# A change to a kernel

A Trainium2 kernel in Tile for eight cores. Each change is traced through the code before it is run; then its result is given, and at the end why.

## The inputs

From the reference program:

~~~python
kernel_name = 'mk_cond_resid_d4_seqx_r2_d6897f'
~~~

The reference program's inputs, by name, type and shape, before any split over the cores:

~~~text
x: bfloat16 [32, 128, 2048]
cond_128: bfloat16 [32, 128]
fside_S_0: bfloat16 [128]
L0_cond_weight: bfloat16 [128, 32, 9]
L0_cond_c_weight: bfloat16 [128, 128]
L1_cond_W0: bfloat16 [128, 128]
L1_cond_b0: bfloat16 [128]
L1_cond_W1: bfloat16 [128, 128]
L1_cond_b1: bfloat16 [128]
L1_cond_W2: bfloat16 [128, 8]
L1_cond_b2: bfloat16 [8]
L1_cond_weight: bfloat16 [8, 128, 128, 1]
L1_cond_bias_k: bfloat16 [8, 128]
L2_cond_weight: bfloat16 [128, 32, 9]
L2_cond_c_weight: bfloat16 [128, 128]
L3_cond_W0: bfloat16 [128, 128]
L3_cond_b0: bfloat16 [128]
L3_cond_W1: bfloat16 [128, 128]
L3_cond_b1: bfloat16 [128]
L3_cond_W2: bfloat16 [128, 8]
L3_cond_b2: bfloat16 [8]
L3_cond_weight: bfloat16 [8, 128, 128, 1]
L3_cond_bias_k: bfloat16 [8, 128]
~~~

## The kernel

This version passes the check below.

~~~python
import math
from concourse import mybir
from concourse.libnrt import PhysicalAddress, logical_to_physical_core_id
from concourse.masks import make_identity
from concourse.replica_groups import get_dma_mask_from_physical
ALL = ("core_a", "core_b", "hbm")
ET = mybir.EngineType
ACT = mybir.ActivationFunctionType
OP = mybir.AluOpType
BF = mybir.dt.bfloat16
F32 = mybir.dt.float32
P, L, K, NS, NE = 128, 2048, 9, 4, 8
PAD = 4
def input_shard_spec():
    return {"x": (ALL, None, None), "cond_128": (ALL, None)}
def rep(ap, n):
    return ap.unsqueeze(1).broadcast_to([ap.shape[0], n, ap.shape[1]])
def kernel(tc, ins, outs):
    nc = tc.nc
    out = outs[0]
    H = 64
    N = 256
    U = 2 * N
    NU = L // U
    with (
        tc.sbuf_pool(name="const", bufs=1) as cp,
        tc.sbuf_pool(name="work", bufs=2) as wp,
        tc.psum_pool(name="psum", bufs=8) as pp,
    ):
        def ps():
            return pp.tile([P, 512], F32, name="ps", tag="ps")
        def sb(shape, dt, name):
            return cp.tile(shape, dt, name=name)
        condT = sb([P, NS], BF, "condT")
        W0, W1, W2, b0, b1, b2, Wn, bkz, wn, cw = ({} for _ in range(10))
        for l in (1, 3):
            W0[l] = sb([P, P], BF, f"W0_{l}")
            W1[l] = sb([P, P], BF, f"W1_{l}")
            W2[l] = sb([P, NE], BF, f"W2_{l}")
            b0[l] = sb([P, 1], BF, f"b0_{l}")
            b1[l] = sb([P, 1], BF, f"b1_{l}")
            b2[l] = sb([P, NE], BF, f"b2_{l}")
            Wn[l] = sb([P, 8, P], BF, f"Wn_{l}")
            bkz[l] = sb([P, P], BF, f"bkz_{l}")
        for l in (0, 2):
            wn[l] = sb([P, 32 * K], BF, f"wn_{l}")
            cw[l] = sb([P, P], BF, f"cw_{l}")
        fs = sb([P, 1], BF, "fs")
        xs = [sb([P, L + 2 * PAD], BF, f"x{s}") for s in range(NS)]
        x2 = [sb([P, L + 2 * PAD], BF, f"x2_{s}") for s in range(2)]
        mine = [t[:, PAD : PAD + L] for t in xs]
        xin = ins["x"]
        def col(ap):
            return ap.unsqueeze(1)
        def xload(q, s, a, b):
            q.dma_start(out=xs[s][:, PAD + a : PAD + b], in_=xin[s, :, a:b])
        def wl(q, l, name, t):
            src = ins[f"L{l}_cond_{name}"]
            if name in ("W0", "W1", "W2"):
                q.dma_start(out=t[l][:], in_=src[:, :])
            elif name in ("b0", "b1"):
                q.dma_start(out=t[l][:], in_=col(src[:]))
            elif name == "b2":
                q.dma_start(out=t[l][0:1, :], in_=src[:].unsqueeze(0))
            elif name == "weight":
                q.dma_start(out=t[l][:].rearrange("p a i -> p (a i)"), in_=src[:, :, :, :].rearrange("k (h a) i u -> (k h) (a i u)", a=8))
            else:
                q.dma_start(out=t[l][:].rearrange("(k r) o -> k r o", r=16)[:, 0, :], in_=src[:, :])
        with tc.manual_schedule(engines={ET.PE, ET.Activation, ET.DVE, ET.Pool, ET.SP}):
            sy, ac, po = nc.sync, nc.scalar, nc.gpsimd
            zero = sb([P, 512], BF, "zero")
            nc.vector.memset(zero[:], 0.0)
            for l in (1, 3):
                nc.vector.memset(b2[l][:], 0.0)
            warm = sb([P, 1], BF, "warm")
            ones = sb([P, P], BF, "ones")
            nc.vector.memset(ones[:], 1.0)
            ones16 = sb([P, P], BF, "ones16")
            nc.vector.memset(ones16[:], 1.0 / 16)
            sy.dma_start(out=condT[:], in_=ins["cond_128"][:, :].rearrange("b d -> d b"))
            wl(sy, 1, "W0", W0)
            wl(sy, 1, "b0", b0)
            wl(sy, 1, "W1", W1)
            wl(sy, 1, "W2", W2)
            sy.dma_start(out=wn[0][:], in_=ins["L0_cond_weight"][:, :, :].rearrange("o c k -> o (c k)"))
            wl(sy, 1, "weight", Wn)
            xload(sy, 0, 0, 520)
            xload(sy, 0, 520, 1032)
            wl(sy, 3, "W0", W0)
            wl(sy, 3, "b0", b0)
            wl(sy, 3, "W1", W1)
            wl(sy, 3, "W2", W2)
            xload(sy, 0, 1032, L)
            sy.dma_start(out=wn[2][:], in_=ins["L2_cond_weight"][:, :, :].rearrange("o c k -> o (c k)"))
            wl(sy, 3, "weight", Wn)
            for s in (1, 2, 3):
                xload(sy, s, 0, L)
            ac.activation(out=warm[:], in_=zero[:, 0:1], func=ACT.Gelu)
            wl(po, 1, "b1", b1)
            wl(po, 1, "b2", b2)
            ident = sb([P, P], BF, "ident")
            po.memset(ident[:], 0.0)
            po.affine_select(out=ident[:], in_=ident[:], compare_op=OP.not_equal, fill=1.0, base=0, pattern=[[-1, P]], channel_multiplier=1)
            po.dma_start(out=cw[0][:], in_=ins["L0_cond_c_weight"][:, :])
            po.dma_start(out=fs[:], in_=col(ins["fside_S_0"][:]))
            po.memset(bkz[1][:], 0.0)
            wl(po, 1, "bias_k", bkz)
            wl(po, 3, "b1", b1)
            wl(po, 3, "b2", b2)
            po.memset(bkz[3][:], 0.0)
            po.dma_start(out=cw[2][:], in_=ins["L2_cond_c_weight"][:, :])
            wl(po, 3, "bias_k", bkz)
            for t in xs + x2:
                nc.vector.memset(t[:, 0:PAD], 0.0)
                nc.vector.memset(t[:, L + PAD : L + 2 * PAD], 0.0)
            maskh = sb([P, 2], F32, "maskh")
            nc.vector.reduce_sum(out=maskh[:], in_=ident[:].rearrange("p (a h c) -> p h a c", h=2, c=32), axis=mybir.AxisListType.XY)
            pat16 = sb([P, 16], F32, "pat16")
            nc.vector.reduce_sum(out=pat16[:], in_=ident[:].rearrange("p (k r) -> p r k", r=16), axis=mybir.AxisListType.X)
            nc.vector.tensor_scalar(out=pat16[:], in0=pat16[:], scalar1=2.0, scalar2=None, op0=OP.mult)
            identR = sb([P, 2, P], BF, "identR")
            nc.vector.tensor_copy(
                out=identR[:].rearrange("p g (j c) -> p g j c", c=H),
                in_=ident[:].rearrange("p (g c) -> p g c", c=H).unsqueeze(2).broadcast_to([P, 2, 2, H]),
            )
            D, pw = {}, {}
            def conv_weights(l, ts, engs):
                if l not in D:
                    D[l] = sb([P, K, 2, 32], BF, f"D{l}")
                p = ps()
                wv = wn[l][:].rearrange("o (c k) -> o k c", k=K)
                for i, t in enumerate(ts):
                    for g in range(4):
                        r = slice(32 * g, 32 * g + 32)
                        nc.tensor.matmul(p[r, 32 * i : 32 * i + 32], lhsT=wv[:, t, :], rhs=ident[:, r], start=True, stop=t != PAD)
                    if t == PAD:
                        for g in range(4):
                            r = slice(32 * g, 32 * g + 32)
                            nc.tensor.matmul(p[r, 32 * i : 32 * i + 32], lhsT=ident[:, r], rhs=ident[:, r], start=False, stop=True)
                src = p[:, 0 : 32 * len(ts)].rearrange("p (t o) -> p t o", o=32)
                for h, eng in enumerate(engs):
                    o = D[l][:, ts[0] : ts[-1] + 1, h, :]
                    if eng is ac:
                        ac.activation(out=o, in_=src, func=ACT.Copy, scale=maskh[:, h : h + 1])
                    else:
                        eng.tensor_scalar(out=o, in0=src, scalar1=maskh[:, h : h + 1], scalar2=None, op0=OP.mult)
            cb = {}
            def conv_bias_mm(l):
                p = ps()
                nc.tensor.matmul(p[:, 0:P], lhsT=cw[l][:], rhs=ident[:], start=True, stop=True)
                t = sb([P, P], BF, f"cwT{l}")
                ac.copy(out=t[:], in_=p[:, 0:P])
                return t
            def conv_bias(l, t):
                p = ps()
                nc.tensor.matmul(p[:, 0:NS], lhsT=t[:], rhs=condT[:], start=True, stop=True)
                cb[l] = sb([P, NS], BF, f"cb{l}")
                ac.activation(out=cb[l][:], in_=p[:, 0:NS], func=ACT.Identity, bias=fs[:])
            hid, attp, sel, epart = {}, {}, {}, {}
            rs, W2rep, b2rep = {}, {}, {}
            def mlp0(l):
                p = ps()
                nc.tensor.matmul(p[:, 0:NS], lhsT=W0[l][:], rhs=condT[:], start=True, stop=True)
                hid[l, 0] = sb([P, NS], BF, f"h0_{l}")
                ac.activation(out=hid[l, 0][:], in_=p[:, 0:NS], func=ACT.Gelu, bias=b0[l][:])
            def mlp1(l):
                p = ps()
                nc.tensor.matmul(p[:, 0:NS], lhsT=W1[l][:], rhs=hid[l, 0][:], start=True, stop=True)
                hid[l, 1] = sb([P, NS], BF, f"h1_{l}")
                ac.activation(out=hid[l, 1][:], in_=p[:, 0:NS], func=ACT.Gelu, bias=b1[l][:])
            def rep16(l):
                for d, t, nm in ((W2rep, W2, "W2rep"), (b2rep, b2, "b2rep")):
                    d[l] = sb([P, P], BF, f"{nm}{l}")
                    nc.vector.tensor_copy(out=d[l][:].rearrange("p (k h) -> p k h", h=16), in_=t[l][:].unsqueeze(2).broadcast_to([P, NE, 16]))
            def mlp2(l):
                p, pz = ps(), ps()
                nc.tensor.matmul(p[:, 0 : NS * NE], lhsT=ones[:], rhs=rep(b2[l][:], NS), start=True, stop=False)
                for n in range(NS):
                    nc.tensor.matmul(p[:, n * NE : (n + 1) * NE], lhsT=hid[l, 1][:, n : n + 1].broadcast_to([P, P]), rhs=W2[l][:], start=False, stop=n == NS - 1)
                nc.tensor.matmul(pz[:, 0:NS], lhsT=W2rep[l][:], rhs=hid[l, 1][:], start=True, stop=False)
                nc.tensor.matmul(pz[:, 0:NS], lhsT=b2rep[l][:], rhs=ones[:, 0:NS], start=False, stop=True)
                mx = sb([P, NS], F32, f"mx_{l}")
                nc.vector.reduce_max(out=mx[:], in_=p[:, 0 : NS * NE].rearrange("p (n k) -> p n k", n=NS), axis=mybir.AxisListType.X)
                z = sb([P, NS], F32, f"z_{l}")
                nc.vector.tensor_sub(out=z[:], in0=pz[:, 0:NS], in1=mx[:])
                ac.activation(out=z[:], in_=z[:], func=ACT.Tanh, scale=0.5)
                nc.vector.tensor_scalar(out=z[:], in0=z[:], scalar1=-1.0, scalar2=1.0, op0=OP.mult, op1=OP.add)
                nc.vector.reciprocal(out=z[:], in_=z[:])
                sel[l] = sb([P, NS, 16], BF, f"sel_{l}")
                nc.vector.scalar_tensor_tensor(out=sel[l][:], in0=z[:].unsqueeze(2).broadcast_to([P, NS, 16]), scalar=-0.5, in1=rep(pat16[:], NS), op0=OP.add, op1=OP.mult)
                epart[l] = sb([P, NS], BF, f"ep_{l}")
                nc.vector.tensor_scalar(out=epart[l][:], in0=z[:], scalar1=-0.5, scalar2=2.0, op0=OP.add, op1=OP.mult)
            pa, AT, AW, aggb = {}, {}, {}, {}
            def agg_mm(l):
                pa[l] = ps()
                pS = ps()
                AT[l] = sb([P, NS, P], BF, f"AT{l}")
                for a in range(8):
                    nc.tensor.matmul(pa[l][:, 64 * a : 64 * a + 64], lhsT=Wn[l][:, a, :], rhs=sel[l][:], start=True, stop=True)
                nc.tensor.matmul(pS[:, 0:NS], lhsT=ones16[:], rhs=epart[l][:], start=True, stop=True)
                rs[l] = sb([P, NS], F32, f"rs_{l}")
                nc.vector.reciprocal(out=rs[l][:], in_=pS[:, 0:NS])
            def agg_evac(l, ss):
                for s in ss:
                    src = pa[l][:].rearrange("p (a n h) -> p n h a", a=8, n=NS)[:, s]
                    nc.vector.scalar_tensor_tensor(
                        out=AT[l][:, s, :].rearrange("p (h a) -> p h a", a=8),
                        in0=src,
                        scalar=rs[l][:, s : s + 1],
                        in1=ident[:].rearrange("p (h a) -> p h a", a=8),
                        op0=OP.mult,
                        op1=OP.add,
                    )
            def agg_att(l):
                attp[l] = sb([P, NS], BF, f"attp_{l}")
                nc.vector.tensor_mul(out=attp[l][:], in0=epart[l][:], in1=rs[l][:])
            def agg_rep(l, ss):
                a, n = ss[0], len(ss)
                banks = [ps(), ps()]
                w = sb([P, 2, n, P], BF, f"AW{l}_{a}")
                for g in range(2):
                    nc.tensor.matmul(banks[g][:, 0 : n * P], lhsT=identR[:, g, :], rhs=AT[l][:, a : a + n, :], start=True, stop=True)
                ac.copy(out=w[:, 0], in_=banks[0][:, 0 : n * P])
                nc.vector.tensor_copy(out=w[:, 1], in_=banks[1][:, 0 : n * P])
                for i, s in enumerate(ss):
                    AW[l, s] = w[:, :, i, :]
            def agg_bias(l, ss):
                a, n = ss[0], len(ss)
                p = ps()
                nc.tensor.matmul(p[:, 0:n], lhsT=bkz[l][:], rhs=attp[l][:, a : a + n], start=True, stop=False)
                for i, s in enumerate(ss):
                    nc.tensor.matmul(p[:, i : i + 1], lhsT=AT[l][:, s, :], rhs=cb[l - 1][:, s : s + 1], start=False, stop=i == n - 1)
                t = sb([P, n], F32, f"aggb{l}_{a}")
                nc.vector.tensor_copy(out=t[:], in_=p[:, 0:n])
                for i, s in enumerate(ss):
                    aggb[l, s] = t[:, i : i + 1]
            y = {}
            def conv_mm(l, q, ts=range(K)):
                s, u = divmod(q, NU)
                if 0 in ts:
                    y[l, q] = [ps(), ps()]
                banks = y[l, q]
                src = xs[s] if l == 0 else x2[s % 2]
                for t in ts:
                    for g in range(2):
                        r = slice(H * g, H * g + H)
                        for j in range(2):
                            c = u * U + j * N + t
                            nc.tensor.matmul(banks[g][H * j : H * j + H, 0:N], lhsT=D[l][r, t, :, :].rearrange("p h o -> p (h o)"), rhs=src[r, c : c + N], start=t == 0, stop=t == K - 1)
            def conv_evac(l, q):
                banks = y[l, q]
                t = wp.tile([P, 2, N], BF, name=f"y{l}", bufs=4)
                ac.copy(out=t[:, 0, :], in_=banks[0][:, 0:N])
                nc.vector.tensor_copy(out=t[:, 1, :], in_=banks[1][:, 0:N])
                y[l, q] = t
            def conv(l, q):
                conv_mm(l, q)
                conv_evac(l, q)
            def mix(l, q):
                s, u = divmod(q, NU)
                t = y.pop((l - 1, q))
                banks = [ps(), ps()]
                for g in range(2):
                    for j in range(2):
                        r = slice(H * j, H * j + H)
                        for h in range(2):
                            o = slice(H * h, H * h + H)
                            nc.tensor.matmul(banks[j][o, 0:N], lhsT=AW[l, s][r, g, o], rhs=t[r, g, :], start=g == 0, stop=g == 1)
                dst = x2[s % 2][:, PAD + u * U : PAD + u * U + U] if l == 1 else mine[s][:, u * U : u * U + U]
                ac.activation(out=dst[:, 0:N], in_=banks[0][:, 0:N], func=ACT.Identity, bias=aggb[l, s])
                nc.vector.tensor_scalar(out=dst[:, N:U], in0=banks[1][:, 0:N], scalar1=aggb[l, s], scalar2=None, op0=OP.add)
            rest = list(range(1, NS))
            def warm_up(n, w):
                p = ps()
                for _ in range(n):
                    nc.tensor.matmul(p[:, 0:w], lhsT=zero[:, 0:P], rhs=zero[:, 0:w], start=True, stop=True)
            warm_up(5, 512)
            mlp0(1)
            warm_up(1, 256)
            mlp1(1)
            rep16(1)
            mlp2(1)
            conv_weights(0, range(0, 4), (ac, ac))
            conv_weights(0, range(4, 9), (ac, ac))
            conv_mm(0, 0, range(0, 4))
            agg_mm(1)
            agg_evac(1, [0])
            conv_mm(0, 0, range(4, 9))
            conv_evac(0, 0)
            agg_rep(1, [0])
            cwT0 = conv_bias_mm(0)
            mlp0(3)
            rep16(3)
            conv_mm(0, 1, range(0, 5))
            conv_bias(0, cwT0)
            mlp1(3)
            conv_mm(0, 1, range(5, 9))
            conv_evac(0, 1)
            agg_att(1)
            agg_bias(1, [0])
            mix(1, 0)
            mlp2(3)
            conv_weights(2, range(9), (ac, ac))
            mix(1, 1)
            conv(0, 2)
            agg_mm(3)
            agg_evac(3, [0])
            conv_mm(2, 0)
            conv_evac(2, 0)
            agg_rep(3, [0])
            cwT2 = conv_bias_mm(2)
            mix(1, 2)
            conv_bias(2, cwT2)
            agg_att(3)
            conv_mm(0, 3)
            agg_bias(3, [0])
            mix(3, 0)
            conv_evac(0, 3)
            nq = NS * NU
            for q in range(1, nq):
                if q + 3 < nq:
                    conv(0, q + 3)
                conv(2, q)
                if q > 1:
                    mix(3, q - 1)
                if q == 1:
                    agg_evac(1, rest)
                    agg_rep(1, rest)
                    agg_bias(1, rest)
                if q + 2 < nq:
                    mix(1, q + 2)
                if q == 2:
                    agg_evac(3, rest)
                if q == 3:
                    agg_rep(3, rest)
                    agg_bias(3, rest)
            mix(3, nq - 1)
        pieces = [(s, c, 512) for s in range(NS) for c in range(0, L, 512)]
        recv = cp.tile([P, NS, 7, L], BF, name="recv")
        outv = out[:, :, :].rearrange("(r s) c l -> s c r l", r=8)
        sets = ((1, 2, 3), (4, 5, 6, 7))
        with tc.collective(replica_groups=[list(range(8))], shared_outs=[recv[:]], sems=2 * len(pieces)) as cc:
            for arm in tc.SwitchCoreId(engines=[ET.Pool, ET.SP], n=128):
                rank = arm.logical % 8
                base = arm.logical - rank
                phys = [logical_to_physical_core_id(base + r, 0) for r in range(8)]
                inc = [bin(get_dma_mask_from_physical(phys[r], phys[0])).count("1") for r in range(8)]
                if rank == 0:
                    cc.wait_entry_barrier(synchronizes=[recv[:]])
                    for i, (s, c, w) in enumerate(pieces):
                        sl = slice(c, c + w)
                        nc.sync.dma_start(out=outv[s, :, 0, sl], in_=mine[s][:, sl])
                        for k, rs in enumerate(sets):
                            a, b = rs[0], rs[-1] + 1
                            cc.wait_inc(cc.sems[2 * i + k], sum(inc[r] for r in rs), acquire=[recv[:, s, a - 1 : b - 1, sl]])
                            nc.sync.dma_start(out=outv[s, :, a:b, sl], in_=recv[:, s, a - 1 : b - 1, sl])
                else:
                    k = 0 if rank in sets[0] else 1
                    tgt = PhysicalAddress.from_phys(phys[0])
                    mask = get_dma_mask_from_physical(arm.pa.phys, phys[0])
                    for i, (s, c, w) in enumerate(pieces):
                        sl = slice(c, c + w)
                        cc.remote_dma(recv[:, s, rank - 1, sl], mine[s][:, sl], remote_sem=cc.sems[2 * i + k], pid=tgt.pnc, routing_id=tgt.rid, dma_engine_mask=mask)
~~~

## The check

Each version is built for the chip and then run in the instruction-level simulator with its race detector on. The run must end, and the outputs must be finite and agree with the reference within bounds. A version can fail by a data race, a semaphore race, a deadlock, NaN or inf, wrong values, a read of memory that it has not written, or a refusal by the build. The simulator fills memory that was never written with NaN and refuses most reads of bytes that still belong to an earlier tile. Tile gives a tile its slot at its first write; tiles of one tag take their slots in the order in which the code first writes them, while other ready work may be reordered; a deadlock over slots is found when the kernel is built. The race detector takes semaphore waits and drains, with what follows from them, as order. Queue order serves between TensorE's matmuls and transposes, except in the row-tile case below; on another engine it does not order a compute instruction's write after an earlier compute instruction's read, whatever the distance. It also counts as data races, when nothing orders them, two engines on one PSUM bank and 32-partition quadrant, reads included; two matmuls from different row tiles of one tiling mode into one bank and quadrant; and two Pool instructions in which different Q7 cores both read or both write the same 16 partitions, the cores being counted from each operand's start partition. A wait on an engine's compute instruction covers its earlier compute instructions. Most reads of SBUF or PSUM bytes last written under another tensor's name are refused, padding included.

## Change 1, to the kernel above

~~~diff
--- before.py
+++ after.py
@@ -83,8 +83,8 @@
             wl(sy, 1, "W1", W1)
             wl(sy, 1, "W2", W2)
             sy.dma_start(out=wn[0][:], in_=ins["L0_cond_weight"][:, :, :].rearrange("o c k -> o (c k)"))
+            xload(sy, 0, 0, 520)
             wl(sy, 1, "weight", Wn)
-            xload(sy, 0, 0, 520)
             xload(sy, 0, 520, 1032)
             wl(sy, 3, "W0", W0)
             wl(sy, 3, "b0", b0)
@@ -276,28 +276,30 @@
                     nc.tensor.matmul(p[:, 0:w], lhsT=zero[:, 0:P], rhs=zero[:, 0:w], start=True, stop=True)
             warm_up(5, 512)
             mlp0(1)
-            warm_up(1, 256)
+            warm_up(2, 256)
             mlp1(1)
+            warm_up(3, 256)
             rep16(1)
             mlp2(1)
             conv_weights(0, range(0, 4), (ac, ac))
             conv_weights(0, range(4, 9), (ac, ac))
+            warm_up(2, 256)
             conv_mm(0, 0, range(0, 4))
             agg_mm(1)
             agg_evac(1, [0])
+            agg_att(1)
+            cwT0 = conv_bias_mm(0)
             conv_mm(0, 0, range(4, 9))
             conv_evac(0, 0)
             agg_rep(1, [0])
-            cwT0 = conv_bias_mm(0)
+            conv_bias(0, cwT0)
             mlp0(3)
             rep16(3)
             conv_mm(0, 1, range(0, 5))
-            conv_bias(0, cwT0)
+            agg_bias(1, [0])
             mlp1(3)
             conv_mm(0, 1, range(5, 9))
             conv_evac(0, 1)
-            agg_att(1)
-            agg_bias(1, [0])
             mix(1, 0)
             mlp2(3)
             conv_weights(2, range(9), (ac, ac))
@@ -305,35 +307,39 @@
             conv(0, 2)
             agg_mm(3)
             agg_evac(3, [0])
+            agg_att(3)
+            cwT2 = conv_bias_mm(2)
             conv_mm(2, 0)
             conv_evac(2, 0)
             agg_rep(3, [0])
-            cwT2 = conv_bias_mm(2)
+            conv_bias(2, cwT2)
             mix(1, 2)
-            conv_bias(2, cwT2)
-            agg_att(3)
             conv_mm(0, 3)
             agg_bias(3, [0])
             mix(3, 0)
             conv_evac(0, 3)
+            agg_evac(1, [1])
             nq = NS * NU
             for q in range(1, nq):
+                s1, r1 = divmod(q + 3, 4)
+                if q > 1 and r1 == 3 and s1 < NS:
+                    agg_evac(1, [s1])
+                s3, r3 = divmod(q + 2, 4)
+                if r3 == 0 and s3 < NS:
+                    agg_evac(3, [s3])
                 if q + 3 < nq:
                     conv(0, q + 3)
                 conv(2, q)
+                if r1 == 0 and s1 < NS:
+                    agg_rep(1, [s1])
+                    agg_bias(1, [s1])
+                if r3 == 1 and 0 < s3 < NS:
+                    agg_rep(3, [s3])
+                    agg_bias(3, [s3])
                 if q > 1:
                     mix(3, q - 1)
-                if q == 1:
-                    agg_evac(1, rest)
-                    agg_rep(1, rest)
-                    agg_bias(1, rest)
                 if q + 2 < nq:
                     mix(1, q + 2)
-                if q == 2:
-                    agg_evac(3, rest)
-                if q == 3:
-                    agg_rep(3, rest)
-                    agg_bias(3, rest)
             mix(3, nq - 1)
         pieces = [(s, c, 512) for s in range(NS) for c in range(0, L, 512)]
         recv = cp.tile([P, NS, 7, L], BF, name="recv")
~~~

### Trace

1. The hunks, in order.
 - Loads: `xload(sy, 0, 0, 520)` moves ahead of `wl(sy, 1, "weight", Wn)` on the SP queue. It touches xs[0] and Wn[1].
 - Prologue: `warm_up` goes from (1, 256) to (2, 256), and (3, 256) and (2, 256) are added. Each takes one "ps" tile.
 - Prologue: `agg_att(1)`, `conv_bias_mm(0)`, `conv_bias(0, cwT0)` and `agg_bias(1, [0])` move earlier.
 - Layer 3: `agg_att(3)`, `conv_bias_mm(2)` and `conv_bias(2, cwT2)` move earlier.
 - Before the loop: `agg_evac(1, [1])` is added.
 - Loop: the evacuation, replication and bias of samples 1 to 3 go from one call each over `rest` to one sample at a time, chosen by `divmod(q + 3, 4)` and `divmod(q + 2, 4)`. This touches pa, AT, AW, aggb and the "ps" slots.

2. The load swap. Both DMAs write separate tiles, and their readers (`conv_mm(0, 0, ...)` and `agg_mm(1)`) depend on their own tile. Order on the SP queue is not completion order, but Tile generates the semaphore waits for both. The swap changes only arrival time.

3. The warm-up tiles. Each call writes a fresh `ps()` with `start=True` from `zero`, which was memset at the head. Nothing reads the result. All writes are full-K matmuls from TensorE. At the last added call the other "ps" tiles belong to finished MLP work and `conv_weights`, whose readers come earlier in the code. The slots can be freed.

4. The prologue moves.
 - `agg_att(1)` reads epart[1] (from `mlp2(1)`) and rs[1] (from `agg_mm(1)`). Both are earlier.
 - `conv_bias_mm(0)` reads cw[0] and ident, both produced on the Pool queue.
 - `conv_bias(0, cwT0)` follows the copy that writes cwT0, and also reads condT and fs.
 - `agg_bias(1, [0])` reads bkz[1], attp[1], AT[1][:, 0, :] and cb[0]. `agg_evac(1, [0])`, `agg_att(1)` and `conv_bias(0, cwT0)` all stand above it.
 - `mix(1, 0)` then finds AW[1, 0] and aggb[1, 0].
 The Python names and the bytes are present.

5. The layer 3 moves. `agg_att(3)` follows `agg_mm(3)`. `conv_bias(2, cwT2)` writes cb[2] before `agg_bias(3, [0])`. `agg_rep(3, [0])` comes after `agg_evac(3, [0])`. These close as in step 4.

6. Does holding pa[1] and pa[3] longer exhaust eight PSUM slots?
 - In the prologue, around `conv_bias_mm(0)`, the live tiles are y[0,0] (2), pa[1], pS and the new p, which is 5.
 - The heaviest point before the loop is `conv_mm(0, 3)` followed by `agg_bias(3, [0])` and `mix(3, 0)`. There y[0,3] takes 2, the bias 1, mix 2, and pa[1] and pa[3] 2, which is 7.
 - In the loop every `conv` is evacuated at once, so pa[1] and pa[3] leave 6 slots. Each helper takes at most 2 at a time, and their releases hang on instructions earlier in the code.
 - The slots cannot form a rotating ring. In the original, far more than eight "ps" tiles are first written between `agg_mm(1)` and `agg_evac(1, rest)`.
 No cycle over slots follows.

7. Layer 3 indices in the loop, with `s3, r3 = divmod(q + 2, 4)`.
 - q = 1 gives (0, 3): nothing. q = 2 gives (1, 0): `agg_evac(3, [1])`. q = 3 gives (1, 1): `agg_rep(3, [1])` and `agg_bias(3, [1])`.
 - q = 6 evacuates sample 2 and q = 7 replicates it. q = 10 and q = 11 do the same for sample 3.
 - q = 14 gives s3 = 4, which `s3 < NS` drops. So does q = 15.
 - The first use of sample 1 is `mix(3, 4)` at q = 5, after q = 3.
 Each AT[3] slice is written one trip before it is read.

8. Layer 1 indices, with `s1, r1 = divmod(q + 3, 4)`. The question is whether every AT[1] slice is written before `agg_rep(1, [s1])`.
 - q = 1 gives (1, 0): `agg_rep(1, [1])` and `agg_bias(1, [1])`. Slice 1 was written by the added `agg_evac(1, [1])` before the loop.
 - q = 2 gives (1, 1) and q = 3 gives (1, 2): nothing.
 - q = 4 gives 7 = 4·1 + 3, so (1, 3): `agg_evac(1, [s1])` runs with s1 = 1. That writes slice 1 a second time, not slice 2.
 - q = 5 gives 8, so (2, 0): `agg_rep(1, [2])` runs. Its matmul is `rhs=AT[l][:, a : a + n, :]` with a = 2, n = 1.
 - q = 8 gives 11, so (2, 3): only here does `agg_evac(1, [2])` write slice 2.
 - q = 9 gives 12, so (3, 0): `agg_rep(1, [3])` reads slice 3.
 - q = 12 gives 15, so (3, 3): slice 3 is written here.
 Samples 2 and 3 are read three trips before their writes.

9. Could any other line fill those bytes? AT[l] is created in `agg_mm` with `sb([P, NS, P], BF, f"AT{l}")`, with no memset. The only writer is `scalar_tensor_tensor` in `agg_evac`, into `AT[l][:, s, :]`. The executed calls before q = 5 are [0], [1] and [1]. Slice 2 is therefore unwritten on every schedule, since the later write at q = 8 is ordered after the read as a write-after-read.

10. What the read returns. AT1 is a tile of its own tag in the `bufs=1` const pool, so no earlier tile used its slot. Its other slices are written, so the tile as a whole has an address. The bytes of slice 2 hold the simulator's NaN fill.
 - TensorE multiplies them with identR, giving NaN in both banks. The copies put NaN into AW[1, 2].
 - `agg_bias(1, [2])` uses `lhsT=AT[l][:, s, :]` too, so aggb[1, 2] is NaN.
 - `mix(1, q + 2)` for q = 6 is `mix(1, 8)`, sample 2. It writes NaN into x2[0], which conv layer 2 and `mix(3, 8)` carry to mine[2] and the output.

11. The second write of slice 1 at q = 4 changes nothing. pa[1] and rs[1] are unchanged, and the earlier readers of AT[1][:, 1, :] are ordered by Tile. pa[1] stays allocated to q = 12, which step 6 covers. The collective part is untouched.

12. Forecast. The build and slot accounting should go through, and no race is visible. The certain fault is `agg_rep(1, [2])` at q = 5, then `agg_rep(1, [3])` at q = 9, using AT[1] slices not yet produced. Its root is an unwritten read. Because the bytes belong to the tile itself and not an earlier one, it should show as NaN from the fill rather than as a refused stale read.

Verdict before the run: it produces NaN or inf (chance of passing: 3 in 100).

### Result

The version read memory that it had not written, or went out of bounds.

~~~text
concourse.bass_interp.WorkerFailure: Worker process crashed during simulation: 1 (exit code 1), 2 (exit code 1), 3 (exit code 1), 4 (exit code 1), 5 (exit code 1), 6 (exit code 1), 7 (exit code 1), 8 (exit code 1)
Worker 1 raised RuntimeError: Attempt to read data for sbuf tensor AT1_312 (id: 51) accessed memory that's uninitialized
(The other workers' errors are in this exception's `raised`, and on stderr.)
~~~

## Trying a fix

Steps 8 to 10 found it: the message's uninitialized SBUF tensor AT1_312 is AT[1], whose slice 2 `agg_rep(1, [2])` reads at q = 5. The layer 1 evacuation line must name sample s1 + 1, bounded below NS, so slices 2 and 3 are written at q = 4 and 8.

~~~diff
--- before.py
+++ after.py
@@ -323,6 +323,6 @@
             for q in range(1, nq):
                 s1, r1 = divmod(q + 3, 4)
-                if q > 1 and r1 == 3 and s1 < NS:
-                    agg_evac(1, [s1])
+                if r1 == 3 and s1 + 1 < NS:
+                    agg_evac(1, [s1 + 1])
                 s3, r3 = divmod(q + 2, 4)
                 if r3 == 0 and s3 < NS:
~~~

Slice 1 is written before the loop, slice 2 at q = 4 and slice 3 at q = 8, each one trip before its replication and bias. At q = 12 the bound drops the call. Layer 3 already keeps this spacing. pa[1] is now last read at q = 8, earlier than before, so eight PSUM slots should suffice. The remaining risk is a race that the unwritten read hid. Chance of passing: 92 in 100.

The patched version passed the check.

The pass confirms the spacing: slices 2 and 3 of `AT[1]` are written before their reads, and no hidden race appears. The patched version was not run on a chip. The patch cures the fault and gives up no part of the change. "Steps 8 to 10 found it" is too wide: step 10 predicts NaN passed on where the read is refused. Layer 3 needs no mending.

## Why change 1 failed

The rule comes from the message: most reads of SBUF bytes that were never written are refused, here as "uninitialized". A slice that one call reads needs a write earlier in the code, and `agg_evac` is the only writer of `AT[l]`.

Before the change, `agg_evac(1, rest)` stood directly before `agg_rep(1, rest)`.

A chip would be harmed too: by the code, samples 2 and 3 would be mixed with whatever SBUF held there (not run).

The trace in hindsight. The cause was right, but the predicted symptom was not: the run stopped on a refused read, not on NaN reaching the outputs. Step 8 decided it, and its trips recount correctly.

Step 10 is false in "TensorE multiplies them with identR, giving NaN in both banks": the read of `AT1` is itself refused, so the NaN that the step carries on into `AW[1, 2]`, `aggb[1, 2]` and the output never arises. Its "Its other slices are written" is false as well: at q = 5 slice 3 is also still unwritten. Step 12 is false in "it should show as NaN from the fill rather than as a refused stale read": the message reports "accessed memory that's uninitialized".

Step 6's conclusion held: the simulation started, so the build found no slot cycle. The patched version passed with the reordered prologue in place.

To carry over. When a single evacuation over several samples is split into per-sample calls inside a software-pipelined loop, tabulate by trip which sample each guard and `divmod` selects, and check that each slice is written earlier in the code than the call that reads it, in an earlier trip or in the same one.
